# A change to a kernel

A Trainium2 kernel in raw Bass. Each change is traced through the code before it is run; then its result is given, and at the end why.

## The inputs

The reference program's inputs, by name, type and shape:

~~~text
x: float32 [32, 128, 128]
ctx_768: float32 [32, 120, 96]
g_xattn: float32 [2]
g_ffn: float32 [2]
L0_xattn_Wq: float32 [128, 128]
L0_xattn_bq: float32 [128]
L0_xattn_Wk: float32 [96, 128]
L0_xattn_bk: float32 [128]
L0_xattn_Wv: float32 [96, 128]
L0_xattn_bv: float32 [128]
L0_xattn_Wo: float32 [128, 128]
L0_xattn_bo: float32 [128]
L0_ffn_gate_w: float32 [64, 128]
L0_ffn_gate_bias: float32 [64]
L0_ffn_eg_w: float32 [64, 64, 128]
L0_ffn_eu_w: float32 [64, 64, 128]
L0_ffn_ed_w: float32 [64, 128, 64]
L0_ffn_sg_w: float32 [128, 128]
L0_ffn_su_w: float32 [128, 128]
L0_ffn_sd_w: float32 [128, 128]
L1_xattn_Wq: float32 [128, 1024]
L1_xattn_Wk: float32 [96, 1024]
L1_xattn_Wv: float32 [96, 1024]
L1_xattn_Wo: float32 [1024, 128]
L1_xattn_bo: float32 [128]
L1_ffn_g1: float32 [128]
L1_ffn_g2: float32 [128]
L1_ffn_w_down: float32 [128, 64]
L1_ffn_wq: float32 [64, 64]
L1_ffn_wk: float32 [64, 64]
L1_ffn_wv: float32 [64, 64]
L1_ffn_w_up: float32 [64, 128]
L1_ffn_router_w: float32 [128, 8]
L1_ffn_w1: float32 [8, 128, 256]
L1_ffn_w2: float32 [8, 256, 128]
L1_ffn_w3: float32 [8, 128, 256]
~~~

## The kernel

This version passes the check below. Parts that the changes do not touch are left out, as marked.

~~~python
from contextlib import ExitStack, contextmanager
import numpy as np
import concourse.bass as bass
from concourse import mybir
F32 = mybir.dt.float32
F32R = mybir.dt.float32r
F16 = mybir.dt.float16
BF16 = mybir.dt.bfloat16
I32 = mybir.dt.int32
ALU = mybir.AluOpType
ACT = mybir.ActivationFunctionType
AX = mybir.AxisListType
P = 128
NB = 32
NQ = NB // 4
D = 128
DC = 96
NKV = 120
H = 16
HG = 4
# ... lines 21 to 24 left out
C_DH = 64
# ... lines 26 to 30 left out
def wait(eng, sem, count):
    if isinstance(count, int) and count <= 0:
        return
    eng.wait_ge(sem, count)
@contextmanager
def stepped(eng, start, end, step):
    with eng.Fori(start // step, end // step) as k:
        yield k * step
def absent(base, k, items):
    return isinstance(base, int) and not 0 <= base + k < items
def keep_high(eng, high, x):
    return eng.tensor_copy(high.bitcast(F32R), x)
def keep_low(eng, low, x, high):
    return eng.tensor_tensor(low.bitcast(F32R), x, high, ALU.subtract)
def split_product(pe, out, w, x, start=True, stop=True):
    pe.matmul(out, w[0].bitcast(F32R), x[0].bitcast(F32R), start=start, stop=False)
    pe.matmul(out, w[1].bitcast(F32R), x[0].bitcast(F32R), start=False, stop=False)
    return pe.matmul(out, w[0].bitcast(F32R), x[1].bitcast(F32R), start=False, stop=stop)
def build(nc, x, ctxT, gx, gf, w, consts, out, stop_after=99):
    top = ExitStack()
    with top:
        def sb(name, shape, dt=F32, ctx=top):
            return ctx.enter_context(nc.sbuf_tensor(name, shape, dt))
        in_use = []
        def sem(name):
            in_use.append(nc.alloc_semaphore(name))
            return in_use[-1]
# ... lines 58 to 61 left out
        bank = [top.enter_context(nc.psum_tensor(f"bank{i}", [P, 512], F32)) for i in range(8)]
        X = sb("X", [P, NB, D])
        XC = sb("XC", [P, NB, D])
        stat = sb("stat", [P, 4, NB])
        ident = sb("ident", [P, P])
# ... lines 67 to 73 left out
        small = {}
# ... lines 75 to 77 left out
        for name, shape in (("a_wq", [D, D]), ("a_wk", [DC, D]), ("a_wv", [DC, D]),
                            ("a_bq", [D, 1]), ("a_bk", [D, 1]), ("a_bvc", [D, 1]), ("a_wo", [D, D]), ("a_gate", [D, E0]),
                            ("sgT", [D, D]), ("suT", [D, D]), ("sdT", [D, D]),
                            ("c_wv", [DC, H * C_DH]), ("g1", [D, 1]), ("g2", [D, 1]),
                            ("d_down", [D, LAT]), ("d_q", [LAT, LAT]), ("d_k", [LAT, LAT]),
                            ("d_v", [LAT, LAT]), ("d_router", [D, E1])):
# ... lines 84 to 87 left out
        mT = sb("mT", [DC, H, D])
# ... lines 89 to 132 left out
            def _(pool):
                pool.memset(d_up8[:], 0.0).then_inc(s_zrow, 1)
                pool.memset(ones[:], 1.0)
                pool.wait_ge(s_load, all_loads)
                pool.tensor_copy(ident16[:], ident[:])
                pool.tensor_copy(identh[:], ident[:])
                pool.tensor_copy(causal16[:], causal[:].unsqueeze(1).broadcast_to([P, HG, P]))
            @block.scalar
            def _(act):
                act.wait_ge(s_load, all_loads)
                act.activation(tg[:], gates[:], ACT.Tanh).then_inc(s_tg, 1)
                for g in range(NG):
                    act.wait_ge(s_mt, g + 1)
                    act.activation(mT[:, HG * g:HG * g + HG, :], bank[g][0:DC, :].rearrange("p (h d) -> p h d", h=HG),
                                   ACT.Copy, scale=C_DH ** -0.5)
            @block.tensor
            def _(pe):
                pe.wait_ge(s_load, all_loads)
                for g in range(NG):
                    for j in range(HG):
                        h = HG * g + j
                        last = pe.matmul(bank[g][0:DC, j * D:(j + 1) * D], wkT[:, h, :], wqT[:, h, :],
                                         start=True, stop=True)
                    last.then_inc(s_mt, 1)
            @block.vector
            def _(dve):
                dve.wait_ge(s_tg, 1)
                dve.tensor_scalar(small["a_wo"][:], small["a_wo"][:], tg[:, 0:1], None, ALU.mult)
                dve.tensor_scalar(a_wo8[:], a_wo8[:], tg[0:64, 0:1], None, ALU.mult)
                dve.tensor_scalar(c_wo[:], c_wo[:], tg[:, 1:2], None, ALU.mult)
                dve.tensor_scalar(bo0[:], bo0[:], tg[:, 0:1], None, ALU.mult)
                dve.tensor_scalar(bo1[:], bo1[:], tg[:, 1:2], None, ALU.mult)
                dve.tensor_scalar(small["a_bq"][:], small["a_bq"][:], A_SCALE, None, ALU.mult)
        prep.close()
        def stats(tag, bias=None, second=False, src=X):
            s_v = sem(tag + "_dve")
            s_sq = sem(tag + "_squared")
            s_rs = sem(tag + "_rstd")
            s_exp = sem(tag + "_exponent_set")
# ... lines 172 to 203 left out
                def _(act):
                    if not rms_only:
                        act.wait_ge(s_v, 3)
                    act.activation(sq[:], XC[:], ACT.Square).then_inc(s_sq, 1)
                    if second:
                        act.wait_ge(s_v, 6)
                        act.activation(sq[:], XC[:], ACT.Square).then_inc(s_sq, 1)
# ... lines 211 to 221 left out
        class Norm:
# ... lines 223 to 230 left out
            def scale(self, dve, q, u):
                wait(dve, self.s_turned, q - 1)
                dve.tensor_tensor(self.xn[u][:], XC[:, bass.ds(q * 4, 4), :],
                                  stat[:, 3, bass.ds(q * 4, 4)].unsqueeze(2).broadcast_to([P, 4, D]),
                                  ALU.mult).then_inc(self.s_scaled, 1)
# ... lines 236 to 249 left out
        def over_quads(eng, body):
            body(0, 0)
            body(1, 1)
            with stepped(eng, 2, NQ, 2) as q:
                body(q, 0)
                body(q + 1, 1)
        def attend(tag, ctx, QT, KT, V, nk, wo, raw, dst):
            clamp = raw is not None
            qs = [[sb(f"{tag}_qs_{part}{i}", [P, P], ctx=ctx) for part in ("high", "low")] for i in range(2)]
            ks = [[sb(f"{tag}_ks_{part}{i}", [P, nk], ctx=ctx) for part in ("high", "low")] for i in range(2)]
            kd = [[sb(f"{tag}_kd_{part}{i}", [P, HG, nk], ctx=ctx) for part in ("high", "low")] for i in range(2)]
            vh = [sb(f"{tag}_vh{i}", [nk, H, P], ctx=ctx) for i in range(2)]
            prob = [sb(f"{tag}_prob{i}", [P, HG, nk], ctx=ctx) for i in range(8)]
            probT = [sb(f"{tag}_probT{i}", [nk, HG * P], ctx=ctx) for i in range(2)]
            negmax = sb(tag + "_negmax", [P, 4, HG], ctx=ctx)
            shift = sb(tag + "_shift", [P, 4, HG], ctx=ctx)
            floor = sb(tag + "_floor", [P, 4, HG], ctx=ctx)
            low = sb(tag + "_low", [P, 1], ctx=ctx)
            recip = [sb(f"{tag}_recip{i}", [64, 2 * P], ctx=ctx) for i in range(2)]
            headT = [sb(f"{tag}_headT{i}", [64, 2 * P], ctx=ctx) for i in range(2)]
            score_b, turn_b, out_b = bank[0:4], bank[4:6], bank[6:8]
# ... lines 271 to 275 left out
            s_score = sem(tag + "_scores")
            s_max = sem(tag + "_rowmax")
            s_shift = sem(tag + "_shift_ready")
            s_exp = sem(tag + "_exp")
            s_floor = sem(tag + "_floor_done")
            s_turn = sem(tag + "_probs_turned")
            s_copied = sem(tag + "_probs_copied")
            s_pv = sem(tag + "_pv")
            s_recip = sem(tag + "_recip_ready")
            s_head = sem(tag + "_heads_ready")
            s_y = sem(tag + "_projected")
# ... lines 287 to 289 left out
            def at(bb, k):
                return bb + k // NG, k % NG, (k // NG) % 2
# ... lines 292 to 296 left out
            with nc.Block() as block:
                @block.gpsimd
                def _(pool):
# ... lines 300 to 323 left out
                    def slot(bb, j):
                        b, g, u = at(bb, j)
                        if g == 1 and not absent(bb, j // 4 + 1, NB):
                            spread(b + 1, 1 - u)
                        if g == 2:
                            spread_values(b, u)
                    pipeline_b(pool, slot, 0)
                @block.tensor
                def _(pe):
                    pe.wait_ge(s_clear, 2)
                    def slot(bb, j):
# ... lines 335 to 388 left out
                def _(act):
                    act.wait_ge(s_low, 1)
                    def slot(bb, j):
                        if not absent(bb, (j - 5) // 4, NB) and (clamp or (j - 5) % 2 == 1):
                            copy_probs(act, bb, j - 5)
                        if not absent(bb, j // 4, NB):
# ... lines 395 to 401 left out
                            for h in range(HG):
                                acc = raw[:, bass.ds(n * 4 + h, 1)] if clamp else None
                                i = act.activation(prob[j % 8][:, h, :], score_b[g][:, h * nk:(h + 1) * nk], ACT.Exp,
                                                   bias=shift[:, g, h:h + 1], accum_out=acc)
# ... lines 406 to 408 left out
                def _(dve):
# ... lines 410 to 414 left out
                    def slot(bb, j):
# ... lines 416 to 455 left out
        def pipeline_b(eng, slot, tail):
            for bb in (0, 2):
                for j in range(8):
                    slot(bb, j)
            with stepped(eng, 4, NB - 2, 2) as bb:
                for j in range(8):
                    slot(bb, j)
            for j in range(8 + tail):
                slot(NB - 2, j)
# ... lines 465 to 468 left out
                def _(sp):
                    sp.dma_start(out.rearrange("b t d -> t b d"), X[:]).then_inc(s_dump, 16)
                    sp.wait_ge(s_dump, 16)
        stats("a_stat", bias=bo0)
        att = ExitStack()
# ... lines 474 to 479 left out
        own = ExitStack()
        norm = Norm("a", own, bank[0:2])
        cs = [sb(f"a_cs{i}", [DC, 4, NKV], ctx=own) for i in range(2)]
        s_cs = [sem(f"a_ctx_loaded{i}") for i in range(2)]
        s_kq = sem("a_qk_products")
        s_v = sem("a_v_product")
        s_qcopy = sem("a_q_copied")
        s_kcopy = sem("a_k_copied")
        s_vcopy = sem("a_v_copied")
        s_mean = sem("a_context_summed")
        with nc.Block() as block:
            @block.sync
            def _(sp):
                def body(q, u):
                    wait(sp, s_v, q - 1)
                    wait(sp, s_mean, q - 1)
                    sp.dma_start(cs[u][:], ctxT[bass.ds(q * 4, 4)].rearrange("b e t -> e b t")).then_inc(s_cs[u], 16)
                over_quads(sp, body)
# ... lines 498 to 515 left out
            def _(act):
                def body(q, u):
                    norm.copy(act, q, u)
                    act.wait_ge(norm.s_used, q + 1)
                    act.activation(QT[:, bass.ds(q * 512, 512)], bank[2][:], ACT.Identity, scale=A_SCALE,
                                   bias=small["a_bq"][:, 0:1]).then_inc(s_qcopy, 1)
                over_quads(act, body)
# ... lines 523 to 536 left out
        own = ExitStack()
        attend("a_att", own, QT, KT, V, NKV, a_wo8, raw, Y)
        own.close()
        own = ExitStack()
# ... lines 541 to 550 left out
        with nc.Block() as block:
# ... lines 552 to 566 left out
            def _(act):
                act.wait_ge(s_vm, 1)
                act.activation(vmeanT[:], bank[1][:, 0:NB], ACT.Identity, scale=1.0 / NKV,
                               bias=small["a_bvc"][:, 0:1]).then_inc(s_vmc, 1)
# ... lines 571 to 587 left out
        def experts(tag, XT, combT, nrows, wg, wu, wd, sel, units, start_from_zero, YT):
# ... lines 589 to 591 left out
            wgs = [[sb(f"{tag}_wg_{part}{i}", [P, 512], ctx=own) for part in ("high", "low")] for i in range(2)]
            wus = [[sb(f"{tag}_wu_{part}{i}", [P, 512], ctx=own) for part in ("high", "low")] for i in range(2)]
            wds = [[sb(f"{tag}_wd_{part}{i}", [P, 512], ctx=own) for part in ("high", "low")] for i in range(2)]
# ... lines 595 to 608 left out
            s_wh = sem(tag + "_weights_high")
            s_wl = sem(tag + "_weights_split")
# ... lines 611 to 614 left out
            s_y = sem(tag + "_summed")
# ... lines 616 to 631 left out
            with nc.Block() as block:
                @block.sync
                def _(sp):
                    def group(gr, wb):
# ... lines 636 to 638 left out
                        for dst, src in ((whole[0], wg), (whole[1], wu)):
                            sp.dma_start(dst[:], src[:, bass.ds(gr * 512, 512)]).then_inc(s_w[wb], 16)
# ... lines 641 to 643 left out
                        sp.dma_start(sels[wb][:], sel[:, bass.ds(gr * 512, 512)]).then_inc(s_w[wb], 16)
# ... lines 645 to 649 left out
                def high_weights(dve, gr, wb, k):
# ... lines 651 to 653 left out
                    keep_high(dve, (wgs, wus, wds)[k][wb][0][:], whole[k][:]).then_inc(s_wh, 1)
                def low_weights(pool, gr, wb, k):
                    t = (wgs, wus, wds)[k][wb]
                    pool.wait_ge(s_wh, gr * 3 + k + 1)
                    keep_low(pool, t[1][:], whole[k][:], t[0][:]).then_inc(s_wl, 1)
                @block.gpsimd
                def _(pool):
# ... lines 661 to 664 left out
                    def pair(gr, c, wb, before, prepare=False):
                        for j in range(8):
# ... lines 667 to 669 left out
                            keep_low(pool, hid_low[j % 4][:], hid[j % 2][:], hid_high[j % 4][:]).then_inc(s_h, 1)
# ... lines 671 to 674 left out
                def _(pe):
                    def down(gr, c, k, wb):
# ... lines 677 to 679 left out
                        if u == 0:
                            i = gr * 8 + c + k // 4
                            wait(pe, s_y, i - 1)
# ... lines 683 to 685 left out
                    def pair(gr, c, wb, before, prepare=False):
                        for j in range(8):
# ... lines 688 to 690 left out
                            if j == 0 and isinstance(c, int) and c == 0:
                                pe.wait_ge(s_w[wb], (gr - wb) * 32 + 64)
                                pe.wait_ge(s_wl, gr * 3 + 3)
# ... lines 694 to 711 left out
                def _(act):
                    def pair(gr, c, wb, before, prepare=False):
                        for j in range(8):
                            n = unit(gr, c, j)
                            act.wait_ge(s_g, n + 1)
                            wait(act, s_gu, n - 1)
                            act.activation(act_s[j % 2][:], gate_b[j % 2][:], ACT.Silu).then_inc(s_silu, 1)
                    walk(act, pair)
                @block.vector
                def _(dve):
                    def add(gr, c, k):
# ... lines 723 to 728 left out
                        dve.tensor_tensor(y, down_b[(k // 4) % 2][:], y, ALU.add).then_inc(s_y, 1)
                    def pair(gr, c, wb, before, prepare=False):
                        for j in range(8):
# ... lines 732 to 735 left out
                            dve.tensor_tensor(gu[j % 2][:], up_b[j % 2][:], act_s[j % 2][:], ALU.mult).then_inc(s_gu, 1)
# ... lines 737 to 739 left out
                            dve.tensor_tensor(hid[j % 2][:], comb_b[j % 2][:], gu[j % 2][:], ALU.mult).then_inc(s_p, 1)
                            dve.wait_ge(s_p, n + 1)
                            wait(dve, s_d, n - 3)
                            keep_high(dve, hid_high[j % 4][:], hid[j % 2][:]).then_inc(s_hh, 1)
# ... lines 744 to 754 left out
        def add_experts(tag, YT, gate, store):
# ... lines 756 to 761 left out
            with nc.Block() as block:
                @block.scalar
                def _(act):
                    def body(q, u):
                        wait(act, s_t, q - 1)
                        act.activation(ys[u][:], YT[:, bass.ds(q * 512, 512)], ACT.Copy,
                                       scale=gate).then_inc(s_ys, 1)
                    over_quads(act, body)
                @block.tensor
                def _(pe):
                    def body(q, u):
                        pe.wait_ge(s_ys, q + 1)
                        wait(pe, s_x, q - 1)
                        for j in range(4):
                            t = pe.transpose(bank[u][:, j * P:(j + 1) * P], ys[u][:, j * P:(j + 1) * P], ident[:])
                        t.then_inc(s_t, 1)
                    over_quads(pe, body)
                @block.vector
                def _(dve):
                    def body(q, u):
                        dve.wait_ge(s_t, q + 1)
                        d = X[:, bass.ds(q * 4, 4), :].rearrange("p b d -> p (b d)")
                        dve.tensor_tensor(d, bank[u][:], d, ALU.add).then_inc(s_x, 1)
                    over_quads(dve, body)
                if store:
                    @block.sync
                    def _(sp):
                        def body(q, u):
                            sp.wait_ge(s_x, q + 1)
                            sp.dma_start(out[bass.ds(q * 4, 4)].rearrange("b t d -> t b d"),
                                         X[:, bass.ds(q * 4, 4), :]).then_inc(s_st, 16)
                        over_quads(sp, body)
                        sp.wait_ge(s_st, 16 * NQ)
            own.close()
        BIG = 1e30
        def pad_top(pool, t, first, total, last_sem):
# ... lines 798 to 800 left out
        def route(tag, ctx, XT, combT, norm, gateT, ne, logits_to_scores, keep_store):
            s_logit = sem(tag + "_logits")
            s_xhigh = sem(tag + "_xt_high")
# ... lines 804 to 815 left out
            with nc.Block() as block:
                dve_scores, act_scores, pool_setup = logits_to_scores(router_b, s_logit, finish_comb)
                @block.gpsimd
                def _(pool):
# ... lines 820 to 823 left out
                    def body(q, u):
                        pool.wait_ge(s_xhigh, q + 1)
                        chunk = bass.ds(q * 512, 512)
                        keep_low(pool, XT[1][:, chunk], norm.xs[u][:], XT[0][:, chunk]).then_inc(s_xt, 1)
                    over_quads(pool, body)
                @block.tensor
                def _(pe):
                    def router(q, u):
                        norm.turn(pe, q, u)
                        pe.wait_ge(norm.s_xs, q + 1)
# ... lines 834 to 854 left out
                def _(act):
                    def body(q, u):
                        act.wait_ge(norm.s_turned, q + 1)
                        wait(act, s_xt, q - 1)
                        wait(act, s_logit, q - 1)
                        kw = {} if norm.gain is None else {"scale": norm.gain[:, 0:1]}
                        act.activation(norm.xs[u][:], norm.banks[u][:], ACT.Copy, **kw).then_inc(norm.s_xs, 1)
                        act_scores(act, q, u)
                    over_quads(act, body)
                @block.vector
                def _(dve):
                    def early(q, u):
                        norm.scale(dve, q, u)
                        dve.wait_ge(norm.s_xs, q + 1)
                        keep_high(dve, XT[0][:, bass.ds(q * 512, 512)], norm.xs[u][:]).then_inc(s_xhigh, 1)
                        dve_scores(dve, q, u)
                    def late(q, u):
                        dve.wait_ge(s_ct, q + 1)
                        dve.tensor_copy(combT[:, bass.ds(q * 512, 512)], cbank[u]).then_inc(s_cc, 1)
# ... lines 874 to 896 left out
        XT = [sb(f"b_XT_{part}", [P, NB * P], ctx=moe) for part in ("high", "low")]
        YT = sb("b_YT", [P, NB * P], ctx=moe)
        combT = sb("b_combT", [P, NB * P], F16, ctx=moe)
        own = ExitStack()
        norm = Norm("b", own, bank[0:2])
# ... lines 902 to 916 left out
        def b_scores(router_b, s_logit, finish_comb):
            def dve_scores(dve, q, u):
# ... lines 919 to 941 left out
                chain(dve.tensor_tensor(cw[:], cw[:], ms[:, :, 0:E0], ALU.mult))
                chain(dve.tensor_reduce(ssum[:], cw[:], AX.X, ALU.add))
                chain(dve.tensor_scalar(ssum[:], ssum[:], 1e-8, 1.0 / COMB_UP, ALU.add, ALU.mult))
                dve.reciprocal(ssum[:], ssum[:]).then_inc(s_rc, 1)
                dve.wait_ge(s_rc, q + 1)
                dve.tensor_tensor(cw[:], cw[:], ssum[:].unsqueeze(2).broadcast_to([P, 4, E0]), ALU.mult).then_inc(s_cwd, 1)
# ... lines 948 to 960 left out
        route("b_route", own, XT, combT, norm, small["a_gate"], E0, b_scores, None)
        own.close()
        own = ExitStack()
# ... lines 964 to 967 left out
        sh_w = [[sb(f"sh_w{i}_{part}", [P, P], ctx=own) for part in ("high", "low")] for i in range(3)]
# ... lines 969 to 977 left out
        with nc.Block() as block:
            @block.gpsimd
            def _(pool):
                for k, name in enumerate(("sgT", "suT", "sdT")):
                    pool.wait_ge(s_swh, k + 1)
                    keep_low(pool, sh_w[k][1][:], small[name][:], sh_w[k][0][:]).then_inc(s_swl, 1)
                def body(q, u):
                    pool.wait_ge(s_shhh, q + 1)
                    wait(pool, s_sd, q - 1)
                    keep_low(pool, s_hid_low[u][:], s_hid[u][:], s_hid_high[u][:]).then_inc(s_shh, 1)
                over_quads(pool, body)
            @block.tensor
            def _(pe):
                def first(q, u):
                    wait(pe, s_shp, q - 1)
                    x_parts = [t[:, bass.ds(q * 512, 512)] for t in XT]
                    split_product(pe, bank[u][:], [t[:] for t in sh_w[0]], x_parts)
                    split_product(pe, bank[2 + u][:], [t[:] for t in sh_w[1]], x_parts).then_inc(s_sg, 1)
                def second(q, u):
                    pe.wait_ge(s_shh, q + 1)
                    wait(pe, s_sy, q - 1)
                    split_product(pe, bank[4 + u][:], [t[:] for t in sh_w[2]],
                                  (s_hid_high[u][:], s_hid_low[u][:])).then_inc(s_sd, 1)
                pe.wait_ge(s_swl, 3)
                first(0, 0)
                first(1, 1)
                second(0, 0)
                with stepped(pe, 2, NQ, 2) as q:
                    first(q, 0)
                    second(q - 1, 1)
                    first(q + 1, 1)
                    second(q, 0)
                second(NQ - 1, 1)
            @block.scalar
            def _(act):
                def body(q, u):
                    act.wait_ge(s_sg, q + 1)
                    wait(act, s_shp, q - 1)
                    act.activation(s_silu_t[u][:], bank[u][:], ACT.Silu).then_inc(s_ss, 1)
                over_quads(act, body)
            @block.vector
            def _(dve):
                for k, name in enumerate(("sgT", "suT", "sdT")):
                    keep_high(dve, sh_w[k][0][:], small[name][:]).then_inc(s_swh, 1)
                def body(q, u):
                    dve.wait_ge(s_ss, q + 1)
                    wait(dve, s_shh, q - 1)
                    dve.tensor_tensor(s_hid[u][:], bank[2 + u][:], s_silu_t[u][:], ALU.mult).then_inc(s_shp, 1)
                    dve.wait_ge(s_shp, q + 1)
                    wait(dve, s_sd, q - 1)
                    keep_high(dve, s_hid_high[u][:], s_hid[u][:]).then_inc(s_shhh, 1)
                    dve.wait_ge(s_sd, q + 1)
                    dve.tensor_copy(YT[:, bass.ds(q * 512, 512)], bank[4 + u][:]).then_inc(s_sy, 1)
                over_quads(dve, body)
        own.close()
        experts("b_moe", XT, combT, P, w["b_wgT"], w["b_wuT"], w["b_wdT"], consts["sel0"], E0 * I0 // P, False, YT)
        add_experts("b_add", YT, tg[:, 2:3], False)
        moe.close()
        renew_semaphores()
        if stop_after == 2:
# ... lines 1038 to 1101 stand in the diff
                body(1, 1)
                with stepped(sp, 2, NB, 2) as b:
                    body(b, 0)
# ... lines 1105 to 1143 stand in the diff
                        if g == 0:
# ... lines 1145 to 1262 stand in the diff
            return dump()
        stats("d_stat", second=True)
        Z = XC
        att = ExitStack()
        QT = sb("d_QT", [P, NB * P], ctx=att)
        KT = sb("d_KT", [P, NB * P], ctx=att)
        V = sb("d_V", [P, NB * P], ctx=att)
        own = ExitStack()
        norm = Norm("d", own, bank[0:2], gain=small["g1"])
        wrot = sb("d_wrot", [LAT, 4, P], ctx=own)
        lat = [sb(f"d_lat{i}", [LAT, 512], ctx=own) for i in range(2)]
        part = [sb(f"d_part{i}", [P, 4, 512], ctx=own) for i in range(2)]
        s_wrot = sem("d_wrot_ready")
        s_v0 = sem("d_values_cleared")
        s_latp = sem("d_latent")
        s_lat = sem("d_latent_copied")
        s_rot = sem("d_rope_products")
        s_part = sem("d_rope_parts")
        s_sum = sem("d_rope_summed")
        s_v = sem("d_values")
        s_vcopy = sem("d_values_copied")
        with nc.Block() as block:
            @block.gpsimd
            def _(pool):
                pool.memset(V[:], 0.0).then_inc(s_v0, 1)
                pool.memset(wrot[:], 0.0).then_inc(s_wrot, 1)
                pool.wait_ge(s_wrot, 1)
                for k, name in enumerate(("d_q", "d_k")):
                    src = small[name][:].rearrange("p (h i two) -> p h i two", h=H, two=2)
                    dst = wrot[:, 2 * k, :].rearrange("p (h i two) -> p h i two", h=H, two=2)
                    turned = wrot[:, 2 * k + 1, :].rearrange("p (h i two) -> p h i two", h=H, two=2)
                    pool.tensor_copy(dst[:, :, 0:2, :], src)
                    pool.tensor_copy(turned[:, :, 0:2, 0], src[:, :, :, 1])
                    i = pool.tensor_copy(turned[:, :, 0:2, 1], src[:, :, :, 0])
                i.then_inc(s_wrot, 1)
                def body(q, u):
                    pool.wait_ge(s_part, q + 1)
                    pool.tensor_tensor(QT[:, bass.ds(q * 512, 512)], part[u][:, 0, :], part[u][:, 1, :], ALU.add)
                    pool.tensor_tensor(KT[:, bass.ds(q * 512, 512)], part[u][:, 2, :], part[u][:, 3, :],
                                       ALU.add).then_inc(s_sum, 1)
                over_quads(pool, body)
            @block.tensor
            def _(pe):
                pe.wait_ge(s_wrot, 2)
                def body(q, u):
                    norm.turn(pe, q, u)
                    pe.wait_ge(norm.s_xs, q + 1)
                    wait(pe, s_lat, q)
                    pe.matmul(bank[2][0:LAT, :], small["d_down"][:], norm.xs[u][:], start=True,
                              stop=True).then_inc(norm.s_used, 1)
                    pe.wait_ge(s_lat, q + 1)
                    wait(pe, s_vcopy, q)
                    for j in range(4):
                        t = pe.matmul(bank[3][:, j * LAT:(j + 1) * LAT], lat[u][:, j * P:(j + 1) * P],
                                      small["d_v"][:], start=True, stop=True)
                    t.then_inc(s_v, 1)
                    wait(pe, s_part, q)
                    for k in range(4):
                        t = pe.matmul(bank[4 + k][:], wrot[:, k, :], lat[u][:], start=True, stop=True)
                    t.then_inc(s_rot, 1)
                over_quads(pe, body)
            @block.scalar
            def _(act):
                act.wait_ge(s_v0, 1)
                def body(q, u):
                    norm.copy(act, q, u)
                    act.wait_ge(norm.s_used, q + 1)
                    wait(act, s_rot, q - 1)
                    act.activation(lat[u][:], bank[2][0:LAT, :], ACT.Copy).then_inc(s_lat, 1)
                    act.wait_ge(s_v, q + 1)
                    act.activation(V[:, bass.ds(q * 512, 512)].rearrange("p (b h v) -> p b h v", b=4, h=H)[:, :, :, 0:4],
                                   bank[3][:, 0:4 * LAT].rearrange("p (b h v) -> p b h v", b=4, h=H),
                                   ACT.Copy).then_inc(s_vcopy, 1)
                over_quads(act, body)
            @block.vector
            def _(dve):
                def body(q, u):
                    norm.scale(dve, q, u)
                    dve.wait_ge(s_rot, q + 1)
                    wait(dve, s_sum, q - 1)
                    for k in range(4):
                        t = dve.tensor_tensor(part[u][:, k, :].rearrange("p (b t) -> p b t", b=4),
                                              bank[4 + k][:].rearrange("p (b t) -> p b t", b=4),
                                              rope[:, k, :].unsqueeze(1).broadcast_to([P, 4, P]), ALU.mult)
                    t.then_inc(s_part, 1)
                over_quads(dve, body)
        own.close()
        own = ExitStack()
        attend("dt", own, QT, KT, V, P, d_up8, None, Z)
        own.close()
        att.close()
        stats("e_stat", src=XC)
        moe = ExitStack()
        XT = [sb(f"e_XT_{part}", [P, NB * P], ctx=moe) for part in ("high", "low")]
        YT = sb("e_YT", [P, NB * P], ctx=moe)
        combT = sb("e_combT", [P, NB * P], F16, ctx=moe)
        own = ExitStack()
        norm = Norm("e", own, bank[0:2], gain=small["g2"])
# ... lines 1361 to 1374 left out
        def e_scores(router_b, s_logit, finish_comb):
            def dve_scores(dve, q, u):
# ... lines 1377 to 1380 left out
                dve.tensor_reduce(mx[:], logits, AX.X, ALU.max).then_inc(s_mx, 1)
# ... lines 1382 to 1400 left out
                dve.tensor_tensor(ew[:], ew[:], es[:].unsqueeze(2).broadcast_to([P, 4, E1]), ALU.mult).then_inc(s_ewd, 1)
                dve.wait_ge(s_ewd, q + 1)
                finish_comb(dve, chain, ew[:], q, u)
            def act_scores(act, q, u):
                act.wait_ge(s_lg, q + 1)
                wait(act, s_ev, (q - 2) * E_STEPS + 3)
                act.activation(ex[u][:], lg[u][:], ACT.Exp).then_inc(s_ex, 1)
# ... lines 1408 to 1414 left out
        with nc.Block() as block:
            @block.vector
            def _(dve):
                dve.scalar_tensor_tensor(X[:].rearrange("p b d -> p (b d)"), Z[:].rearrange("p b d -> p (b d)"),
                                         tg[:, 3:4], X[:].rearrange("p b d -> p (b d)"), ALU.mult,
                                         ALU.add).then_inc(s_res, 1)
# ... lines 1421 to 1482 left out
~~~

## The check

Each version is built for the chip and then run in the instruction-level simulator with its race detector on. The run must end, and the outputs must be finite and agree with the reference within bounds. A version can fail by a data race, a semaphore race, a deadlock, NaN or inf, wrong values, a read of memory that it has not written, or a refusal by the build. The simulator fills memory that was never written with NaN and refuses most reads of bytes that still belong to an earlier tile. The race detector takes semaphore waits and drains, with what follows from them, as order. Queue order serves between TensorE's matmuls and transposes, except in the row-tile case below; on another engine it does not order a compute instruction's write after an earlier compute instruction's read, whatever the distance. It also counts as data races, when nothing orders them, two engines on one PSUM bank and 32-partition quadrant, reads included; two matmuls from different row tiles of one tiling mode into one bank and quadrant; and two Pool instructions in which different Q7 cores both read or both write the same 16 partitions, the cores being counted from each operand's start partition. A wait on an engine's compute instruction covers its earlier compute instructions. Most reads of SBUF or PSUM bytes last written under another tensor's name are refused, padding included.

## Change 1, to the kernel above

~~~diff
--- before.py
+++ after.py
@@ -1038,64 +1038,91 @@
             return dump()
         stats("c_stat", bias=bo1)
         att = ExitStack()
-        XT = sb("c_XT", [P, NB * P], ctx=att)
+        XT = [sb(f"c_XT_{part}", [P, NB * P], ctx=att) for part in ("high", "low")]
         own = ExitStack()
         norm = Norm("cn", own, bank[0:2])
+        s_xhigh = sem("cn_high")
         with nc.Block() as block:
             @block.tensor
             def _(pe):
                 over_quads(pe, lambda q, u: norm.turn(pe, q, u))
-            @block.vector
-            def _(dve):
-                over_quads(dve, lambda q, u: norm.scale(dve, q, u))
             @block.scalar
             def _(act):
                 def body(q, u):
                     act.wait_ge(norm.s_turned, q + 1)
-                    act.activation(XT[:, bass.ds(q * 512, 512)], bank[u][:], ACT.Copy).then_inc(norm.s_xs, 1)
+                    act.activation(XT[0][:, bass.ds(q * 512, 512)].bitcast(F32R), bank[u][:], ACT.Copy).then_inc(s_xhigh, 1)
                 over_quads(act, body)
+            @block.vector
+            def _(dve):
+                def low(q, u):
+                    dve.wait_ge(s_xhigh, q + 1)
+                    chunk = bass.ds(q * 512, 512)
+                    keep_low(dve, XT[1][:, chunk], bank[u][:], XT[0][:, chunk]).then_inc(norm.s_xs, 1)
+                norm.scale(dve, 0, 0)
+                norm.scale(dve, 1, 1)
+                low(0, 0)
+                with stepped(dve, 2, NQ, 2) as q:
+                    norm.scale(dve, q, 0)
+                    low(q - 1, 1)
+                    norm.scale(dve, q + 1, 1)
+                    low(q, 0)
+                low(NQ - 1, 1)
         own.close()
         own = ExitStack()
+        def parts(name, shape, count=None):
+            if count is None:
+                return [sb(f"{name}_{part}", shape, ctx=own) for part in ("high", "low")]
+            return [parts(f"{name}{i}", shape) for i in range(count)]
+        mp = parts("c_m", [DC, H, D])
+        wvp = parts("c_wvp", [DC, H * C_DH])
         cs = [sb(f"c_cs{i}", [DC, NKV], ctx=own) for i in range(2)]
-        xs = [sb(f"c_xs{i}", [P, P], ctx=own) for i in range(2)]
-        ts = [sb(f"c_ts{i}", [P, HG * NKV], ctx=own) for i in range(2)]
-        vs = [sb(f"c_vs{i}", [NKV, H, C_DH + 1], ctx=own) for i in range(2)]
-        prob = [sb(f"c_prob{i}", [P, HG, NKV], ctx=own) for i in range(4)]
+        csp = parts("c_csp", [DC, NKV], 2)
+        xs = parts("c_xs", [P, P], 2)
+        ts = parts("c_ts", [P, HG * NKV], 2)
+        vs = [sb(f"c_vs{i}", [NKV, H, P], ctx=own) for i in range(2)]
+        prob = [sb(f"c_prob{i}", [P, HG, NKV], ctx=own) for i in range(8)]
         probT = [sb(f"c_probT{i}", [NKV, HG * P], ctx=own) for i in range(2)]
-        shift = sb("c_shift", [P, 4, HG], ctx=own)
-        recip = sb("c_recip", [P, 2, HG], ctx=own)
-        on = [sb(f"c_on{i}", [P, H * C_DH], ctx=own) for i in range(2)]
+        shift = sb("c_shift", [P, 8, HG], ctx=own)
+        sums = sb("c_sums", [P, 8, HG], ctx=own)
+        recip = sb("c_recip", [P, 8, HG], ctx=own)
         oT = [sb(f"c_oT{i}", [P, 8, P], ctx=own) for i in range(2)]
         key_b, side_b, score_b, turn_b, out_b = bank[0], bank[1], bank[2:4], bank[4:6], bank[6:8]
         s_cs = [sem(f"c_ctx_loaded{i}") for i in range(2)]
+        s_wh = sem("c_weights_high")
+        s_wl = sem("c_weights_split")
+        s_ch = sem("c_ctx_high")
+        s_cl = sem("c_ctx_split")
         s_xs = sem("c_xs_placed")
         s_key = sem("c_keys")
-        s_kcopy = sem("c_keys_copied")
+        s_kh = sem("c_keys_high")
+        s_kcopy = sem("c_keys_split")
         s_score = sem("c_scores")
         s_shift = sem("c_shift_ready")
         s_exp = sem("c_exp")
+        s_recip = sem("c_recip_ready")
+        s_norm = sem("c_probs_normed")
         s_turn = sem("c_probs_turned")
         s_copied = sem("c_probs_copied")
         s_v = sem("c_values")
         s_vcopy = sem("c_values_copied")
+        s_vzero = sem("c_values_cleared")
         s_pv = sem("c_pv")
-        s_recip = sem("c_recip_ready")
-        s_norm = sem("c_heads_normed")
-        s_ot = sem("c_heads_turned")
         s_ocopy = sem("c_heads_copied")
         s_y = sem("c_projected")
         s_add = sem("c_added")
-        s_vones = sem("c_ones_set")
         def at(bb, k):
             return bb + k // NG, k % NG, (k // NG) % 2
         def here(bb, k):
             return not absent(bb, k // 4, NB)
+        def value_columns(t, half):
+            first = t[:].rearrange("p h c -> p (h c)")[:, half * 8 * P:half * 8 * P + C_DH]
+            first = first.unsqueeze(1).unsqueeze(1)
+            return bass.AP(first.tensor, first.offset, [list(first.ap[0]), [2 * P, 4], [P + C_DH, 2], [1, C_DH]])
         with nc.Block() as block:
             @block.sync
             def _(sp):
                 def body(b, u):
-                    wait(sp, s_key, b * 4 - 4)
-                    wait(sp, s_v, b * 2 - 2)
+                    wait(sp, s_cl, b - 1)
                     sp.dma_start(cs[u][:], ctxT[b] if isinstance(b, int) else
                                  ctxT[bass.ds(b, 1)].rearrange("b e t -> e (b t)")).then_inc(s_cs[u], 16)
                 body(0, 0)
@@ -1105,39 +1132,55 @@
                     body(b + 1, 1)
             @block.gpsimd
             def _(pool):
+                pool.wait_ge(s_wh, 1)
+                keep_low(pool, mp[1][:], mT[:], mp[0][:])
+                keep_low(pool, wvp[1][:], small["c_wv"][:], wvp[0][:]).then_inc(s_wl, 1)
                 for u in range(2):
-                    i = pool.memset(vs[u][:, :, C_DH:C_DH + 1], 1.0)
-                i.then_inc(s_vones, 1)
-                def body(b, u):
+                    i = pool.memset(vs[u][:], 0.0)
+                i.then_inc(s_vzero, 1)
+                def place_tokens(b, u):
                     wait(pool, s_score, b * 4 - 4)
-                    pool.tensor_copy(xs[u][:], XT[:, bass.ds(b * P, P)]).then_inc(s_xs, 1)
-                body(0, 0)
-                body(1, 1)
-                with stepped(pool, 2, NB, 2) as b:
-                    body(b, 0)
-                    body(b + 1, 1)
+                    for part in range(2):
+                        i = pool.tensor_copy(xs[u][part][:].bitcast(F32R), XT[part][:, bass.ds(b * P, P)])
+                    i.then_inc(s_xs, 1)
+                def low_context(b, u):
+                    pool.wait_ge(s_ch, b + 1)
+                    keep_low(pool, csp[u][1][:], cs[u][:], csp[u][0][:]).then_inc(s_cl, 1)
+                low_context(0, 0)
+                place_tokens(0, 0)
+                def slot(bb, j):
+                    if here(bb, j - 3):
+                        n = bb * 4 + (j - 3)
+                        k = (j - 3) % 8
+                        pool.wait_ge(s_recip, n + 1)
+                        pool.tensor_tensor(prob[k][:], prob[k][:],
+                                           recip[:, k, :].unsqueeze(2).broadcast_to([P, HG, NKV]),
+                                           ALU.mult).then_inc(s_norm, 1)
+                    if j % 4 == 2 and here(bb, j + 4):
+                        b, g, u = at(bb, j + 4)
+                        low_context(b, u)
+                        place_tokens(b, u)
+                pipeline_b(pool, slot, 3)
             @block.tensor
             def _(pe):
+                pe.wait_ge(s_wl, 1)
                 def values(b, u, half):
-                    wait(pe, s_ocopy, b * 2 - 4 + half)
                     wait(pe, s_vcopy, b * 2 + half)
-                    pe.matmul(side_b[0:NKV, :], cs[u][:], small["c_wv"][:, half * 512:(half + 1) * 512],
-                              start=True, stop=True).then_inc(s_v, 1)
+                    if half == 1:
+                        wait(pe, s_add, b - 2)
+                    split_product(pe, side_b[0:NKV, :], [t[:] for t in csp[u]],
+                                  [t[:, half * 512:(half + 1) * 512] for t in wvp]).then_inc(s_v, 1)
                 def slot(bb, j):
                     if here(bb, j):
                         b, g, u = at(bb, j)
                         n = bb * 4 + j
                         if g == 0:
-                            pe.wait_ge(s_cs[u], (b - u) * 8 + 16)
+                            pe.wait_ge(s_cl, b + 1)
                         wait(pe, s_kcopy, n)
                         for h in range(HG):
-                            t = pe.matmul(key_b[:, h * NKV:(h + 1) * NKV], mT[:, g * HG + h, :], cs[u][:],
-                                          start=True, stop=True)
+                            t = split_product(pe, key_b[:, h * NKV:(h + 1) * NKV], [m[:, g * HG + h, :] for m in mp],
+                                              [c[:] for c in csp[u]])
                         t.then_inc(s_key, 1)
-                        if g == 0:
-                            values(b, u, 0)
-                        if g == 2:
-                            values(b, u, 1)
                     if here(bb, j - 1):
                         b, g, u = at(bb, j - 1)
                         n = bb * 4 + (j - 1)
@@ -1145,118 +1188,123 @@
                             pe.wait_ge(s_xs, b + 1)
                         pe.wait_ge(s_kcopy, n + 1)
                         wait(pe, s_exp, n - 1)
-                        pe.matmul(score_b[g % 2][:, 0:HG * NKV], xs[u][:], ts[g % 2][:], start=True,
-                                  stop=True).then_inc(s_score, 1)
-                    if here(bb, j - 4):
-                        b, g, u = at(bb, j - 4)
-                        n = bb * 4 + (j - 4)
-                        pe.wait_ge(s_exp, n + 1)
-                        wait(pe, s_copied, n - 1)
-                        for h in range(HG):
-                            t = pe.transpose(turn_b[g % 2][0:NKV, h * P:(h + 1) * P], prob[g][:, h, :], ident[:])
-                        t.then_inc(s_turn, 1)
+                        split_product(pe, score_b[g % 2][:, 0:HG * NKV], [t[:] for t in xs[u]],
+                                      [t[:] for t in ts[g % 2]]).then_inc(s_score, 1)
                     if here(bb, j - 5):
                         b, g, u = at(bb, j - 5)
                         n = bb * 4 + (j - 5)
+                        pe.wait_ge(s_norm, n + 1)
+                        wait(pe, s_copied, n - 1)
+                        for h in range(HG):
+                            t = pe.transpose(turn_b[g % 2][0:NKV, h * P:(h + 1) * P], prob[(j - 5) % 8][:, h, :],
+                                             ident[:])
+                        t.then_inc(s_turn, 1)
+                    if here(bb, j - 7):
+                        b, g, u = at(bb, j - 7)
+                        n = bb * 4 + (j - 7)
+                        half = g // 2
                         pe.wait_ge(s_copied, n + 1)
-                        pe.wait_ge(s_vcopy, b * 2 + 1 + g // 2)
-                        wait(pe, s_norm, n - 1)
+                        if g % 2 == 0:
+                            pe.wait_ge(s_vcopy, b * 2 + 1 + half)
+                            wait(pe, s_ocopy, b * 2 - 1 + half)
                         for h in range(HG):
-                            t = pe.matmul(out_b[g % 2][:, h * (C_DH + 1):(h + 1) * (C_DH + 1)],
-                                          probT[g % 2][:, h * P:(h + 1) * P], vs[u][:, g * HG + h, :],
-                                          start=True, stop=True)
+                            pair = (g % 2) * 2 + h // 2
+                            t = pe.matmul(out_b[half][:, pair * P:(pair + 1) * P], vs[u][:, g * HG + h, :],
+                                          probT[g % 2][:, h * P:(h + 1) * P], start=(h % 2 == 0), stop=(h % 2 == 1))
                         t.then_inc(s_pv, 1)
-                    if (j - 8) % 2 == 1 and here(bb, j - 8):
-                        b, g, u = at(bb, j - 8)
-                        half = g // 2
-                        pe.wait_ge(s_norm, b * 4 + 2 + 2 * half)
-                        if half == 0:
-                            wait(pe, s_add, b)
+                    if j % 4 in (0, 3) and here(bb, j):
+                        b, g, u = at(bb, j)
+                        values(b, u, g // 2)
+                    if (j - 10) % 4 == 3 and here(bb, j - 10):
+                        b, g, u = at(bb, j - 10)
+                        pe.wait_ge(s_ocopy, b * 2 + 2)
+                        if isinstance(b, int) and b >= NB - 3:
+                            pe.wait_ge(s_vcopy, NB * 2)
+                            if b > NB - 3:
+                                pe.wait_ge(s_add, b)
                         else:
-                            pe.wait_ge(s_ocopy, b * 2 + 1)
-                        if not (isinstance(b, int) and b >= NB - 2):
-                            pe.wait_ge(s_vcopy, b * 2 + 5 + half)
-                        for k in range(4):
-                            t = pe.transpose(side_b[:, k * P:(k + 1) * P],
-                                             on[u][:, (half * 4 + k) * P:(half * 4 + k + 1) * P], ident[:])
-                        t.then_inc(s_ot, 1)
-                    if (j - 9) % 4 == 3 and here(bb, j - 9):
-                        b, g, u = at(bb, j - 9)
-                        pe.wait_ge(s_ocopy, b * 2 + 2)
-                        if not (isinstance(b, int) and b >= NB - 3):
                             pe.wait_ge(s_vcopy, b * 2 + 7)
                         for k in range(8):
                             t = pe.matmul(side_b[:, 0:D], oT[u][:, k, :], c_wo[:, k, :], start=(k == 0), stop=(k == 7))
                         t.then_inc(s_y, 1)
-                pipeline_b(pe, slot, 9)
+                pipeline_b(pe, slot, 10)
             @block.scalar
             def _(act):
-                act.wait_ge(s_vones, 1)
-                def copy_values(b, u, half):
-                    act.wait_ge(s_v, b * 2 + 1 + half)
-                    wait(act, s_pv, b * 4 - 4)
-                    act.activation(vs[u][:, half * 8:half * 8 + 8, 0:C_DH],
-                                   side_b[0:NKV, :].rearrange("p (h v) -> p h v", h=8), ACT.Copy).then_inc(s_vcopy, 1)
+                act.wait_ge(s_vzero, 1)
                 def slot(bb, j):
-                    if here(bb, j) and j % 4 in (0, 2):
-                        b, g, u = at(bb, j)
-                        copy_values(b, u, g // 2)
+                    if j % 4 in (0, 1) and here(bb, j - 1):
+                        b, g, u = at(bb, j - 1)
+                        half = g // 2
+                        act.wait_ge(s_v, b * 2 + 1 + half)
+                        wait(act, s_pv, b * 4 - 4)
+                        act.activation(value_columns(vs[u], half),
+                                       side_b[0:NKV, :].rearrange("p (r s v) -> p r s v", r=4, s=2),
+                                       ACT.Copy).then_inc(s_vcopy, 1)
+                    if here(bb, j - 6):
+                        b, g, u = at(bb, j - 6)
+                        n = bb * 4 + (j - 6)
+                        act.wait_ge(s_turn, n + 1)
+                        wait(act, s_pv, n - 1)
+                        act.activation(probT[g % 2][:], turn_b[g % 2][0:NKV, :], ACT.Copy).then_inc(s_copied, 1)
                     if here(bb, j - 1):
                         b, g, u = at(bb, j - 1)
                         n = bb * 4 + (j - 1)
+                        k = (j - 1) % 8
                         act.wait_ge(s_shift, n + 1)
-                        wait(act, s_turn, n - 3)
+                        wait(act, s_turn, n - 7)
                         for h in range(HG):
-                            i = act.activation(prob[g][:, h, :], score_b[g % 2][:, h * NKV:(h + 1) * NKV], ACT.Exp,
-                                               bias=shift[:, g, h:h + 1])
+                            i = act.activation(prob[k][:, h, :], score_b[g % 2][:, h * NKV:(h + 1) * NKV], ACT.Exp,
+                                               bias=shift[:, k, h:h + 1], accum_out=sums[:, k, h:h + 1])
                         i.then_inc(s_exp, 1)
-                    if here(bb, j - 4):
-                        b, g, u = at(bb, j - 4)
-                        n = bb * 4 + (j - 4)
-                        act.wait_ge(s_turn, n + 1)
-                        wait(act, s_pv, n - 1)
-                        act.activation(probT[g % 2][:], turn_b[g % 2][0:NKV, :], ACT.Copy).then_inc(s_copied, 1)
-                pipeline_b(act, slot, 4)
+                pipeline_b(act, slot, 6)
             @block.vector
             def _(dve):
+                keep_high(dve, mp[0][:], mT[:])
+                keep_high(dve, wvp[0][:], small["c_wv"][:]).then_inc(s_wh, 1)
+                def high_context(b, u):
+                    dve.wait_ge(s_cs[u], (b - u) * 8 + 16)
+                    wait(dve, s_v, b * 2 - 2)
+                    keep_high(dve, csp[u][0][:], cs[u][:]).then_inc(s_ch, 1)
+                high_context(0, 0)
                 def slot(bb, j):
                     if here(bb, j):
                         b, g, u = at(bb, j)
                         n = bb * 4 + j
                         dve.wait_ge(s_key, n + 1)
                         wait(dve, s_score, n - 1)
-                        dve.tensor_copy(ts[g % 2][:], key_b[:, 0:HG * NKV]).then_inc(s_kcopy, 1)
+                        keep_high(dve, ts[g % 2][0][:], key_b[:, 0:HG * NKV]).then_inc(s_kh, 1)
+                        dve.wait_ge(s_kh, n + 1)
+                        keep_low(dve, ts[g % 2][1][:], key_b[:, 0:HG * NKV], ts[g % 2][0][:]).then_inc(s_kcopy, 1)
+                    if (j - 11) % 4 == 3 and here(bb, j - 11):
+                        b, g, u = at(bb, j - 11)
+                        dve.wait_ge(s_y, b + 1)
+                        d = X[:, bass.ds(b, 1), :].rearrange("p b d -> p (b d)")
+                        dve.tensor_tensor(d, side_b[:, 0:D], d, ALU.add).then_inc(s_add, 1)
                     if here(bb, j - 1):
                         b, g, u = at(bb, j - 1)
                         n = bb * 4 + (j - 1)
                         dve.wait_ge(s_score, n + 1)
-                        wait(dve, s_exp, n - 3)
-                        dve.tensor_reduce(shift[:, g, :], score_b[g % 2][:, 0:HG * NKV].rearrange("p (h k) -> p h k", h=HG),
+                        wait(dve, s_exp, n - 7)
+                        dve.tensor_reduce(shift[:, (j - 1) % 8, :],
+                                          score_b[g % 2][:, 0:HG * NKV].rearrange("p (h k) -> p h k", h=HG),
                                           AX.X, ALU.max, negate=True).then_inc(s_shift, 1)
-                    if here(bb, j - 6):
-                        b, g, u = at(bb, j - 6)
-                        n = bb * 4 + (j - 6)
-                        dve.wait_ge(s_pv, n + 1)
-                        o = out_b[g % 2][:, 0:HG * (C_DH + 1)].rearrange("p (h v) -> p h v", h=HG)
-                        dve.reciprocal(recip[:, g % 2, :], o[:, :, C_DH]).then_inc(s_recip, 1)
-                        dve.wait_ge(s_recip, n + 1)
-                        wait(dve, s_ot, b * 2 - 3 + g // 2)
-                        dve.tensor_tensor(on[u][:, g * 256:(g + 1) * 256].rearrange("p (h v) -> p h v", h=HG),
-                                          o[:, :, 0:C_DH], recip[:, g % 2, :].unsqueeze(2).broadcast_to([P, HG, C_DH]),
-                                          ALU.mult).then_inc(s_norm, 1)
+                    if here(bb, j - 3):
+                        n = bb * 4 + (j - 3)
+                        k = (j - 3) % 8
+                        dve.wait_ge(s_exp, n + 1)
+                        wait(dve, s_norm, n - 7)
+                        dve.reciprocal(recip[:, k, :], sums[:, k, :]).then_inc(s_recip, 1)
                     if (j - 8) % 2 == 1 and here(bb, j - 8):
                         b, g, u = at(bb, j - 8)
                         half = g // 2
-                        dve.wait_ge(s_ot, b * 2 + 1 + half)
+                        dve.wait_ge(s_pv, b * 4 + 2 + 2 * half)
                         wait(dve, s_y, b - 1)
                         dve.tensor_copy(oT[u][:, half * 4:half * 4 + 4, :].rearrange("p k t -> p (k t)"),
-                                        side_b[:]).then_inc(s_ocopy, 1)
-                    if (j - 9) % 4 == 3 and here(bb, j - 9):
-                        b, g, u = at(bb, j - 9)
-                        dve.wait_ge(s_y, b + 1)
-                        d = X[:, bass.ds(b, 1), :].rearrange("p b d -> p (b d)")
-                        dve.tensor_tensor(d, side_b[:, 0:D], d, ALU.add).then_inc(s_add, 1)
-                pipeline_b(dve, slot, 9)
+                                        out_b[half][:]).then_inc(s_ocopy, 1)
+                    if j % 4 == 2 and here(bb, j + 4):
+                        b, g, u = at(bb, j + 4)
+                        high_context(b, u)
+                pipeline_b(dve, slot, 11)
         own.close()
         att.close()
         if stop_after == 3:
~~~

### Trace

1. Hunks in the diff's order.
 - XT becomes a high/low pair, 2 x 16 KiB. In the first block ACT writes XT[0] and raises s_xhigh, and DVE writes XT[1] and raises norm.s_xs.
 - New pairs mp, wvp, csp, xs, ts. vs widens to [NKV, H, P], prob goes to 8 slots, shift/sums/recip to 8, and on goes away.
 - Semaphores s_wh, s_wl, s_ch, s_cl, s_kh, s_vzero are added; s_ot and s_vones are dropped.
 - SP: cs reload now waits s_cl.
 - Pool: weight splits, vs clear, token placement, low context, probability normalisation (j-3).
 - PE: split keys and scores, turn at j-5, pv at j-7 into out_b[half], values at j%4 in (0,3), projection at j-10.
 - ACT: value copy at j%4 in (0,1), probT copy at j-6, exp at j-1 with accum_out.
 - DVE: high parts, add at j-11, shift j-1, reciprocal j-3, oT copy j-8.

2. First block. DVE runs scale 0, scale 1, low 0, then scale 2, low 1, scale 3, low 2. Is bank[u] read by two engines at once? ACT reads it first, and low waits `dve.wait_ge(s_xhigh, q + 1)`, so the two reads are ordered. `keep_low(dve, XT[1][:, chunk], bank[u][:], XT[0][:, chunk])` has one PSUM and one SBUF input, and the Trainium skill's PSUM page allows one PSUM tensor input to VectorE. The wait inside norm.turn is left out.

3. Weight splits. DVE writes mp[0] and wvp[0], with s_wh on the second. Pool waits s_wh 1, writes mp[1] and wvp[1], and raises s_wl; PE waits s_wl 1. Every part has a writer before its read. All operands start at partition 0, so Pool's cores stay on their own partitions.

4. Context. SP's load for b waits s_cl b-1, which covers the Pool read for b-2 and, through s_ch, the DVE read. high_context waits `s_v, b * 2 - 2`, meaning values(b-2, 1); the key products of b-2 are earlier on PE and finish in program order. csp reuse is ordered.

5. value_columns. Steps 2P=256 and P+C_DH=192 put even heads at columns 0-63 and odd heads at 64-127 of their own 128. The last element is 3*256+192+63 = 1023, inside the half's 8*128. s_vzero reaches PE through ACT's s_vcopy. Two matmuls per pair, start on h%2==0, accumulate one pair at a time, so a later start clears bits only of finished pairs.

6. Eight-slot rings. With n = bb*4+(j-1) and k = n%8, exp waits s_turn n-7, which is the turn of n-8; that turn waited s_norm, which waited s_recip. prob and sums are covered. shift waits s_exp n-7, and recip waits s_norm n-7.

7. Slot order, with t = 4b+g. PE slot t does key(t), score(t-1), turn(t-5), pv(t-7), then values and projection. ACT slot t does the value copy first, then probT copy(t-6), then exp(t-1). Can each ACT wait be met by PE work that does not need ACT's later instructions?
 - t=1: copy of values(0,0); `wait(act, s_pv, b * 4 - 4)` has -4 and is skipped.
 - t=4: values(0,1), skipped. t=5: b=1, count 0, skipped. t=8: values(1,1), count 0, skipped.
 - t=9 (bb=2, j=1): j-1=0, at(2,0) gives b=2, g=0, half 0. ACT waits s_v >= 5, which values(2,0) at PE slot 8 supplies. It then waits s_pv >= 4.

8. Which PE instruction brings s_pv to 4? It is pv(3), since each pv(n) adds one. It sits under `if here(bb, j - 7)`, so t=10. It first executes `pe.wait_ge(s_copied, n + 1)`, i.e. s_copied >= 4. That count comes from ACT's probT copy of n=3, under `if here(bb, j - 6)`, i.e. ACT slot t=9. In that slot the printed order puts the value copy before the probT copy.

9. Count of s_copied when ACT reaches slot 9: slots 6, 7 and 8 made copies 0, 1 and 2, so it stands at 3. PE can finish pv(0) at slot 7, pv(1) at slot 8 and pv(2) at slot 9, leaving s_pv at 3. At PE slot 10, turn(5) already asks `wait(pe, s_copied, n - 1)` = 4 and stops there; pv(3) behind it asks 4 too. ACT sits at s_pv >= 4 and its queue cannot pass that wait. The cycle is ACT value copy(2,0) -> pv(3) -> probT copy(3) -> behind the value copy on ACT.

10. Could another incrementer break it? s_pv is raised only after the pv group and s_copied only by ACT's probT copy; no other printed line in the block raises either. The removed code had its value copy for b=2 at t=8, with probT copy(3) at ACT slot 7 and pv(3) at PE slot 8, so the same wait count was met then. Moving probT to j-6 and pv to j-7 while the value copy moved only one slot closes the cycle.

11. Does ACT get to slot 9 at all? Slot 8 copies probT(2), which needs turn(2) at PE slot 7, which needs norm(2) from Pool slot 5; exp(7) needs shift(7) at DVE slot 8, which needs score(7) at PE slot 8. values(2,0) at the end of PE slot 8 waits s_vcopy 4, raised at the start of ACT slot 8, whose pv count is 0. Everything up to there can run.

12. A second place. The projection of b=0 at PE slot 13 waits s_vcopy 7, the copy of values(3,0), which needs s_pv >= 8; pv(7) is at PE slot 14. That is another cycle of the same origin, but slot 9 comes first.

13. The other side_b orders hold on paper: values(b,1) waits s_add b-2, and the projection waits the value copies. out_b reuse waits s_ocopy 2b-1+half. The space total cannot be formed because top-level tensors are left out.

14. Weighing. No race or illegal operand was found in the printed lines before the third context's values. The ACT/PE cycle at slot 9 depends on counts and queue order alone, so it holds on every schedule. The forecast is a deadlock.

Verdict before the run: it deadlocks (chance of passing: 3 in 100).

### Result

The version deadlocked.

~~~text
DeadlockException: Deadlock detected!
simulate(): machine quiescent with 49 timeline(s) still parked — deadlock:
  core 0 I-10953: parked on SemWait { wait: SyncWait { sync_type: semaphore, id: 129, ant_name: Some("c_pv"), wait_mode: sem_ge_imm, wait_value: Some(4), wait_reg: None }, receive_overhead_ns: 8 }
  core 0 I-11393: parked on SemWait { wait: SyncWait { sync_type: semaphore, id: 116, ant_name: Some("c_keys"), wait_mode: sem_ge_imm, wait_value: Some(12), wait_reg: None }, receive_overhead_ns: 11 }
  core 0 I-18218: parked on SemWait { wait: SyncWait { sync_type: semaphore, id: 114, ant_name: Some("c_ctx_split"), wait_mode: sem_ge_reg, wait_value: None, wait_reg: Some("SP_tmp_9512") }, receive_overhead_ns: 0 }
  core 0 I-9572: parked on SemWait { wait: SyncWait { sync_type: semaphore, id: 122, ant_name: Some("c_recip_ready"), wait_mode: sem_ge_imm, wait_value: Some(9), wait_reg: None }, receive_overhead_ns: 35 }
[cut]
~~~

## Trying a fix

Steps 8, 9 and 12 hold: c_pv stands at 3 under ACT's wait for 4. `b * 4 - 4` asks for both halves of the old `vs[u]`, yet `value_columns` writes one. Half 0 needs only groups 0 and 1, which is `b * 4 - 6`; this also frees step 12's projection.

~~~diff
--- before.py
+++ after.py
@@ -1237,5 +1237,5 @@
                         half = g // 2
                         act.wait_ge(s_v, b * 2 + 1 + half)
-                        wait(act, s_pv, b * 4 - 4)
+                        wait(act, s_pv, b * 4 - 6 + 2 * half)
                         act.activation(value_columns(vs[u], half),
                                        side_b[0:NKV, :].rearrange("p (r s v) -> p r s v", r=4, s=2),
~~~

Copy(b,0) at ACT slot 4b+1 now waits for pv(4b-7) at PE slot 4b, and the projection at PE slot 4b+1 waits only for that copy. Copy(b,1) keeps 4b-4, met at PE slot 4b+2. The halves hold disjoint heads, so no reader of the old values is overtaken. The remaining risks are a race detector coarser than the halves, and later wrong values or a race that the deadlock hid. Chance of passing: 88 in 100.

The patched version passed the check.

The run confirms that the check's deadlock is gone and that no race or wrong value lay behind it; the patched version was not run on a chip. The patch cures the fault: it drops only order that half 0 did not need, and gives up nothing of the change. One forecast phrase is false: the projection does not wait "only for that copy", since `pe.wait_ge(s_ocopy, b * 2 + 2)` precedes it.

## Why change 1 failed

A wait on an in-order engine must not need an instruction queued behind it on the same engine. The rule rests on the Trainium skill's PSUM page, which calls ScalarE's queue strict FIFO. Before the change, the probT copy that the awaited pv needs ran one slot ahead of the value copy, so the whole-buffer count was harmless. A chip would hang too (not run).

The trace in hindsight. The forecast was right. Steps 7 to 9 decided it, and step 12's second cycle holds too. The patched version lacks that one as well, since half 0 of b=3 asks s_pv for 6, which pv(5) brings at PE slot 12, ahead of the projection at slot 13. Step 2 left norm.turn's wait open because its lines are left out, and step 13 left the space total open; the pass of the patched version closes both for the check only.

To carry over. When pipeline stages are moved to other slots, recount each buffer-reuse wait: name the slot that gives its last increment, and check that this does not depend on an instruction queued behind the wait on the same in-order engine. A wait counted for a whole buffer can be too strong for a write of half of it.
